# A change to a kernel

A Trainium2 kernel in Tile. Each change is traced through the code before it is run; then its result is given, and at the end why.

## The inputs

From the reference program:

~~~python
kernel_name = 'mk_decoder_preln_d1_seqx_r4_d495e4'
~~~

The reference program's inputs, by name, type and shape:

~~~text
x: float32 [2, 1024, 256]
ctx_1024: float32 [2, 154, 256]
fside_Bx16xSxS2_0: float32 [2, 16, 1024, 154]
mask_Bx16xSxS2_bk1: bool [2, 16, 1024, 154]
L0_attn_w_qkv: float32 [256, 768]
L0_attn_w_out: float32 [512, 256]
L0_attn_alpha: float32 [16]
L0_attn_beta: float32 [16]
L0_xattn_Wq: float32 [256, 1024]
L0_xattn_bq: float32 [1024]
L0_xattn_Wk: float32 [256, 1024]
L0_xattn_bk: float32 [1024]
L0_xattn_Wv: float32 [256, 1024]
L0_xattn_bv: float32 [1024]
L0_xattn_Wo: float32 [1024, 256]
L0_xattn_bo: float32 [256]
L0_ffn_gate_w: float32 [8, 256]
L0_ffn_gate_b: float32 [8]
L0_ffn_w1: float32 [8, 256, 352]
L0_ffn_b1: float32 [8, 352]
L0_ffn_w3: float32 [8, 256, 352]
L0_ffn_b3: float32 [8, 352]
L0_ffn_w2: float32 [8, 352, 256]
L0_ffn_b2: float32 [8, 256]
L0_ffn_sw1: float32 [256, 352]
L0_ffn_sb1: float32 [352]
L0_ffn_sw3: float32 [256, 352]
L0_ffn_sb3: float32 [352]
L0_ffn_sw2: float32 [352, 256]
L0_ffn_sb2: float32 [256]
~~~

## The kernel

This version passes the check below. Parts that the changes do not touch are left out, as marked.

~~~python
from contextlib import ExitStack
import concourse.bass as bass
import concourse.tile as tile
from concourse import mybir
from concourse.masks import make_identity
from concourse._compat import with_exitstack
F32 = mybir.dt.float32
U8 = mybir.dt.uint8
I32 = mybir.dt.int32
AF = mybir.ActivationFunctionType
ALU = mybir.AluOpType
AX = mybir.AxisListType
P = 128
BLK = 512
TPB = BLK // P
LN_EPS = 1e-5
DEN_EPS = 1e-6
MASKED = 2.0**64
FLOOR = 2.0**60
@with_exitstack
def tile_decoder_layer(
    ctx: ExitStack,
# ... lines 23 to 50 left out
):
    nc = tc.nc
    B, T, D = x.shape
    H, SK = fside.shape[1], fside.shape[3]
    E, _, HID = w1.shape
    DK = Wq.shape[1] // H
    ND = D // P
    NBB = T // BLK
    NBLK = B * NBB
    NO = Wq.shape[1] // P
    HG = 4
    KR = SK - P
    HP = 64
    NR = 2 * H
    HCH = [(c * P, min(P, HID - c * P)) for c in range((HID + P - 1) // P)]
    NHC = len(HCH)
    NTOK = B * T
    NB = 2 * NTOK // P + E - 1
    REG = NTOK + 1
    PSUM = bass.MemoryType.PSUM
    const = ctx.enter_context(tc.tile_pool(name="const", bufs=1))
    resid = ctx.enter_context(tc.tile_pool(name="resid", bufs=1))
    small = ctx.enter_context(tc.tile_pool(name="small", bufs=3))
    xnp = ctx.enter_context(tc.tile_pool(name="xn", bufs=2))
    rwp = ctx.enter_context(tc.tile_pool(name="rw", bufs=1))
    xctx = ExitStack()
    xconst = xctx.enter_context(tc.tile_pool(name="xconst", bufs=1))
    ps_mm = ctx.enter_context(tc.tile_pool(name="ps_mm", bufs=3, space=PSUM))
    ps_tp = ctx.enter_context(tc.tile_pool(name="ps_tp", bufs=1, space=PSUM))
    ps_sc = ctx.enter_context(tc.tile_pool(name="ps_sc", bufs=2, space=PSUM))
    turns = [-(10**6)]
    def mm_tile():
        turns[0] += 1
        if turns[0] > 0 and turns[0] % 4 == 0:
            return tp_tile()
        return ps_mm.tile([P, 512], F32, tag="mm", name="mm")
    def tp_tile():
        return ps_tp.tile([P, 512], F32, tag="tp", name="tp")
    def sc_tile():
        return ps_sc.tile([P, 2, 512], F32, tag="sc", name="sc")
    ident = const.tile([P, P], F32, tag="ident", name="ident")
    make_identity(nc, ident)
    xr = [resid.tile([P, TPB, D], F32, tag=f"xr{i}", name=f"xr{i}") for i in range(NBLK)]
    def load_x(blk, parts=1):
        b, r = divmod(blk, NBB)
        n = TPB // parts
        for i in range(parts):
            q0 = r * BLK + i * n * P
            nc.sync.dma_start(
                out=xr[blk][:, i * n : (i + 1) * n, :],
                in_=x[b, q0 : q0 + n * P, :].rearrange("(t p) d -> p t d", p=P),
            )
    load_x(0, 2)
    Wq_sb = xconst.tile([P, ND, NO * P], F32, tag="Wq", name="Wq_sb")
    bq_sb = const.tile([P, NO], F32, tag="bq", name="bq_sb")
    bk_sb = const.tile([P, NO], F32, tag="bk", name="bk_sb")
    bv_sb = const.tile([P, NO], F32, tag="bv", name="bv_sb")
    bo_bc = const.tile([P, D], F32, tag="bo", name="bo_bc")
    iota_f = const.tile([P, NB], F32, tag="iota_f", name="iota_f")
    part_f = const.tile([P, 1], F32, tag="part_f", name="part_f")
    U_sb = const.tile([P, P], F32, tag="U", name="U_sb")
    ones_sb = const.tile([P, P], F32, tag="ones", name="ones_sb")
    gT_sb = const.tile([P, ND, E], F32, tag="gT", name="gT_sb")
    gb_bc = const.tile([P, E], F32, tag="gb", name="gb_bc")
    b1_sb = const.tile([P, NHC, E + 1], F32, tag="b1", name="b1_sb")
    b3_sb = const.tile([P, NHC, E + 1], F32, tag="b3", name="b3_sb")
    kT = xconst.tile([P, NO, B * SK], F32, tag="kT", name="kT")
    v_sb = xconst.tile([P, B, H * DK], F32, tag="v", name="v_sb")
    vr_sb = xconst.tile([P, B, H * DK], F32, tag="vr", name="vr_sb")
# ... lines 120 to 125 left out
    keep = const.tile([P, E * TPB], F32, tag="keep", name="keep")
    keep2 = const.tile([P, E * 2], F32, tag="keep2", name="keep2")
# ... lines 128 to 130 left out
    part_i = const.tile([P, 1], I32, tag="part_i", name="part_i")
    nc.gpsimd.iota(part_i, pattern=[[0, 1]], base=0, channel_multiplier=1)
    nc.vector.tensor_copy(part_f, part_i)
    iota_i = const.tile([P, NB], I32, tag="iota_i", name="iota_i")
    nc.gpsimd.iota(iota_i, pattern=[[1, NB]], base=0, channel_multiplier=0)
    nc.vector.tensor_copy(iota_f, iota_i)
    tok2 = const.tile([P, NTOK // P], F32, tag="tok2", name="tok2")
# ... lines 138 to 142 left out
    halves = const.tile([P, E], F32, tag="halves", name="halves")
    nc.vector.tensor_scalar_mul(halves, iota_f[:, :E], 0.5)
    DX = D + 2
    x_tab = tc.dram_tile([E * REG, DX], F32, name="x_tab")
    y_tab = tc.dram_tile([2 * NTOK + P, D], F32, name="y_tab")
    half = const.tile([P, 1], F32, tag="half", name="half")
    nc.gpsimd.memset(half, -0.5)
    rank = const.tile([P, E], F32, tag="rank", name="rank")
    for e in range(E):
        nc.gpsimd.memset(rank[:, e : e + 1], float(E - e))
    def layernorm_early(blk, lnT):
        src = xr[blk]
        first = blk == 0
        st = small.tile([P, TPB, 6], F32, tag="st", name="st")
        mv = small.tile([P, TPB, 2], F32, tag="mv", name="mv")
        rstd = small.tile([P, TPB], F32, tag="rstd", name="rstd")
        nmr = small.tile([P, TPB], F32, tag="nmr", name="nmr")
# ... lines 160 to 170 left out
        xn = xnp.tile([P, TPB, DX], F32, tag="xn", name="xn")
# ... lines 172 to 194 left out
    def layernorm(blk, lnT, xn, t0=0, nt=TPB):
        src = xr[blk]
        tiles = range(t0, t0 + nt)
        st = small.tile([P, TPB, 6], F32, tag="st", name="st")
        mv = small.tile([P, TPB, 2], F32, tag="mv", name="mv")
# ... lines 200 to 204 left out
        rstd = small.tile([P, TPB], F32, tag="rstd", name="rstd")
        some = slice(t0, t0 + nt)
# ... lines 207 to 230 left out
    def ln_tiles(blk):
        return (
            resid.tile([P, ND, BLK], F32, tag=f"lnT{blk}", name=f"lnT{blk}"),
            xnp.tile([P, TPB, DX], F32, tag="xn", name="xn"),
        )
    def lnT_tile(blk):
        return resid.tile([P, ND, BLK], F32, tag=f"lnT{blk}", name=f"lnT{blk}")
    lnTq = {}
    kw = xctx.enter_context(tc.tile_pool(name="kw", bufs=1))
    bctx = ExitStack()
    def pool(name, bufs, **kw_):
        return bctx.enter_context(
            tc.tile_pool(name=name, bufs=bufs, reuse_waits="tile", **kw_)
        )
# ... lines 245 to 249 left out
    lp = linear.enter_context(tc.tile_pool(name="lp", bufs=2, side="right"))
    weights = ExitStack()
    wk = weights.enter_context(tc.tile_pool(name="wk", bufs=1, side="right"))
    ab = kw.tile([NR, 1], F32, tag="ab", name="ab")
    nc.sync.dma_start(out=ab, in_=alpha_beta)
    wqkv_sb = kw.tile([P, ND, 3 * D], F32, tag="wqkv", name="wqkv_sb")
    nc.sync.dma_start(out=wqkv_sb, in_=w_qkv.rearrange("(c p) o -> p c o", p=P))
    load_x(1)
    ctxT_sb = wk.tile([P, ND, B * SK], F32, tag="ctxT", name="ctxT_sb")
    nc.sync.dma_start(out=ctxT_sb, in_=ctxT.rearrange("(c p) k -> p c k", p=P))
    nc.sync.dma_start(out=bk_sb, in_=bk)
    Wk_sb = wk.tile([P, ND, NO * P], F32, tag="Wk", name="Wk_sb")
    nc.sync.dma_start(out=Wk_sb, in_=Wk.rearrange("(c p) o -> p c o", p=P))
    Wv_sb = wk.tile([P, ND, H * DK], F32, tag="Wv", name="Wv_sb")
    nc.sync.dma_start(out=Wv_sb, in_=Wv.rearrange("(c p) o -> p c o", p=P))
    wout_sb = kw.tile([P, 2 * ND, D], F32, tag="wout", name="wout_sb")
    nc.sync.dma_start(out=wout_sb, in_=w_out.rearrange("(c p) o -> p c o", p=P))
    for blk in range(2, NBLK):
# ... lines 268 to 277 left out
    HD = D // H
    NX = 2 * ND
    TG = P // NR
    TQ = BLK // TG
    sel = kw.tile([P, NX, NR], F32, tag="sel", name="sel")
    selT = kw.tile([P, NX * P], F32, tag="selT", name="selT")
    decay = kw.tile([P, NX], F32, tag="decay", name="decay")
    def rows_of(j):
        return slice(j * NR, (j + 1) * NR)
    def make_selT(j):
        st = selT[rows_of(j), :]
        nc.gpsimd.memset(st, 1.0)
        nc.gpsimd.affine_select(
            out=st, in_=st, compare_op=ALU.is_ge, fill=0.0, base=0,
            pattern=[[1, NX * P]], channel_multiplier=-HD,
        )
        nc.gpsimd.affine_select(
            out=st, in_=st, compare_op=ALU.is_ge, fill=0.0, base=HD - 1,
            pattern=[[-1, NX * P]], channel_multiplier=HD,
        )
    def make_sel():
        nc.gpsimd.memset(sel, 1.0)
        nc.gpsimd.affine_select(
            out=sel, in_=sel, compare_op=ALU.is_ge, fill=0.0, base=0,
            pattern=[[P, NX], [-HD, NR]], channel_multiplier=1,
        )
        nc.gpsimd.affine_select(
            out=sel, in_=sel, compare_op=ALU.is_ge, fill=0.0, base=HD - 1,
            pattern=[[-P, NX], [HD, NR]], channel_multiplier=-1,
        )
# ... lines 308 to 320 left out
    ctx2 = wk.tile([P, ND, B, KR], F32, tag="ctx2", name="ctx2")
    v2 = wk.tile([B * KR, H * DK], F32, tag="v2", name="v2")
    nbk = wk.tile([P, NO], F32, tag="nbk", name="nbk")
    def prepare_kv():
        for b in range(B):
            nc.gpsimd.tensor_copy(ctx2[:, :, b, :], ctxT_sb[:, :, b * SK + P : (b + 1) * SK])
        nc.gpsimd.memset(vr_sb, 0.0)
        nc.gpsimd.tensor_scalar(nbk, bk_sb, -1.0 / (MASKED * float(DK) ** 0.5), None, ALU.mult)
    def keys(o):
        ps = mm_tile()
        for c in range(ND):
            nc.tensor.matmul(
                ps[:, : B * SK], lhsT=Wk_sb[:, c, o * P : (o + 1) * P],
                rhs=ctxT_sb[:, c, :], start=(c == 0), stop=(c == ND - 1),
            )
        nc.scalar.activation(
            kT[:, o, :], ps[:, : B * SK], AF.Identity, bias=nbk[:, o : o + 1],
            scale=-1.0 / (MASKED * float(DK) ** 0.5),
        )
    def vals(b, n0):
        ps = mm_tile()
        for c in range(ND):
            nc.tensor.matmul(
                ps, lhsT=ctxT_sb[:, c, b * SK : b * SK + P],
                rhs=Wv_sb[:, c, n0 : n0 + 512],
                start=(c == 0), stop=(c == ND - 1),
            )
        nc.scalar.copy(v_sb[:, b, n0 : n0 + 512], ps)
# ... lines 349 to 366 left out
    def bias_rows():
        b_rows = wk.tile([E + 1, 2 * HID], F32, tag="brow", name="b_rows")
        for i, bt in enumerate((b1_sb, b3_sb)):
            tp = mm_tile()
            for c, (h0, hn) in enumerate(HCH):
                nc.tensor.transpose(
                    tp[: E + 1, h0 : h0 + hn], bt[:hn, c, :], ident[:hn, :hn]
                )
            nc.scalar.copy(b_rows[:, i * HID : (i + 1) * HID], tp[: E + 1, :HID])
        nc.sync.dma_start(out=b_tab, in_=b_rows)
    later = []
    mapped = []
    state = [
        lp.tile([P, 2, NX], F32, tag=f"state{b}", name=f"state{b}", bufs=1) for b in range(B)
    ]
    class Linear:
        def __init__(self, blk):
            self.blk = blk
            self.b, self.r = divmod(blk, NBB)
            self.k, self.q, self.rks = {}, {}, {}
        def begin(self):
            self.num = lp.tile([P, NX, BLK], F32, tag="num", name="num", bufs=1)
            self.rden = lp.tile([P, TQ], F32, tag="rden", name="rden", bufs=1)
        def project(self, o):
            ps = mm_tile()
            for c in range(ND):
                nc.tensor.matmul(
                    ps, lhsT=wqkv_sb[:, c, o * P : (o + 1) * P], rhs=lnTa[self.blk][:, c, :],
                    start=(c == 0), stop=(c == ND - 1),
                )
            return ps
        def make(self, what, c):
            dst = lp.tile([P, BLK], F32, tag=what, name=what)
            getattr(self, what)[c] = dst
            ps = self.project(c + (ND if what == "k" else 0))
            e = lp.tile([P, BLK], F32, tag="e", name="e")
            nc.scalar.activation(e, ps, AF.Exp)
            nc.scalar.activation(dst, ps, AF.Relu)
            mapped.append(
                lambda: nc.vector.scalar_tensor_tensor(dst, e, 1.0, dst, ALU.min, ALU.add)
            )
        def make_v(self, c):
            ps = self.project(2 * ND + c)
            k = self.k[c]
            later.append(lambda: nc.vector.tensor_tensor(k, ps, k, ALU.mult))
        def scan(self, kv, c, f, out, data):
            xi = f * ND + c
            at = state[self.b][:, kv, xi : xi + 1]
            nc.vector.tensor_tensor_scan(
                out, decay[:, xi : xi + 1].to_broadcast([P, BLK]), data,
                at if self.r else 0.0, ALU.mult, ALU.add,
            )
            if self.r < NBB - 1:
                nc.vector.tensor_copy(at, out[:, BLK - 1 :])
        def scan_k(self, c, f):
            self.rks[c, f] = lp.tile([P, BLK], F32, tag="rks", name="rks", bufs=4)
            self.scan(0, c, f, self.rks[c, f], self.k[c])
        def times_q(self, c, f):
            nc.vector.tensor_tensor(self.rks[c, f], self.rks[c, f], self.q[c], ALU.mult)
        def scan_kv(self, c, f):
            self.scan(1, c, f, self.num[:, f * ND + c, :], self.k[c])
        def num_q(self, c, f):
            n = self.num[:, f * ND + c, :]
            nc.vector.tensor_tensor(n, n, self.q[c], ALU.mult)
# ... lines 431 to 441 left out
            def take():
                nc.vector.tensor_scalar_max(self.rden, den[:, :TQ], DEN_EPS)
                nc.vector.reciprocal(self.rden, self.rden)
# ... lines 445 to 461 left out
        def result(self, t0):
            ps = mm_tile()
            po = ps.rearrange("p (t d) -> p t d", d=D)
            for i in range(2):
                at = (t0 + i) * P
                for xi in range(NX):
                    nc.tensor.matmul(
                        po[:, i, :], lhsT=self.num[:, xi, at : at + P],
                        rhs=wout_sb[:, xi, :], start=(xi == 0), stop=(xi == NX - 1),
                    )
            dst = xr[self.blk][:, t0 : t0 + 2, :]
            later.append(lambda: nc.vector.tensor_tensor(dst, po, dst, ALU.add))
# ... lines 474 to 512 left out
    def take_later():
        for take in mapped + later:
            take()
        mapped.clear()
        later.clear()
# ... lines 518 to 520 left out
    NT = NTOK // P
    book = rwp.tile([P, 3 * NT * E], F32, tag="book", name="book")
    hot = book[:, : 2 * NT * E].rearrange("p (i t e) -> p i t e", i=2, e=E)
    pos = book[:, 2 * NT * E :].rearrange("p (t e) -> p t e", e=E)
    zero = book[:, :DX]
    def add_bo(blk):
        nc.gpsimd.tensor_tensor(
            xr[blk], xr[blk], bo_bc.unsqueeze(1).to_broadcast([P, TPB, D]), ALU.add
        )
    def query_norm(blk):
        lnTq[blk] = lnT_tile(blk)
        yield from layernorm_early(blk, lnTq[blk])
        add_bo(blk)
# ... lines 534 to 539 left out
    with region:
        L = [Linear(blk) for blk in range(NBLK)]
# ... lines 542 to 608 left out
        xq = xnp.tile([P, TPB, DX], F32, tag="xn", name="xn")
# ... lines 610 to 626 left out
    HL = HID - (NHC - 1) * P
    O3, O2 = ND * HID, 2 * ND * HID
    WROW = O2 + NHC * D
# ... lines 630 to 644 left out
    def router(part, blk, lnT, xn, t0, nt):
        tiles = range(t0, t0 + nt)
# ... lines 647 to 653 left out
        lg3 = lg[:, : nt * E].rearrange("p (t e) -> p t e", e=E)
        def wide(ap):
            return ap.unsqueeze(2).to_broadcast([P, nt, E])
        def row(ap):
            return ap.unsqueeze(1).to_broadcast([P, nt, E])
        def both(ap):
            return ap.unsqueeze(1).to_broadcast([P, 2, nt, E])
        m = small.tile([P, nt], F32, tag=f"rm{nt}", name="rm")
        sc = small.tile([P, nt, E], F32, tag=f"rsc{nt}", name="rsc", bufs=2)
        bi = small.tile([P, nt, E], F32, tag=f"rbi{nt}", name="rbi", bufs=2)
        eq = small.tile([P, nt, E], F32, tag=f"req{nt}", name="req", bufs=2)
        m2 = small.tile([P, 2, nt], F32, tag=f"rm2{nt}", name="rm2")
        eq2 = small.tile([P, 2, nt, E], F32, tag=f"req2{nt}", name="req2", bufs=2)
# ... lines 667 to 676 left out
        some = slice(t0, t0 + nt)
# ... lines 678 to 688 left out
        ch = small.tile([P, E, nt], F32, tag=f"rc{nt}", name="rc", bufs=2)
        cc = small.tile([P, E, nt], F32, tag=f"rcc{nt}", name="rcc", bufs=2)
# ... lines 691 to 697 left out
        nc.vector.tensor_reduce(xn[:, some, D + 1], eq, AX.X, ALU.add)
        nc.gpsimd.tensor_copy(xn[:, some, D], tok2[:, ts])
        yield
        pp = mm_tile()
# ... lines 702 to 705 left out
        nc.tensor.matmul(
            pp[:, : nt * E], lhsT=ones_sb, rhs=cc.rearrange("p e t -> p (e t)"),
            start=False, stop=True,
        )
        pt = mm_tile()
        nc.tensor.matmul(pt[:, :E], lhsT=ones_sb, rhs=cc[:, :, nt - 1], start=True, stop=True)
        yield
        nc.vector.tensor_tensor(
            pos[:, ts, :], pp[:, : nt * E].rearrange("p (e t) -> p t e", e=E),
            row(carry[part]), ALU.add,
        )
        nc.vector.tensor_tensor(eq2, hot[:, :, ts, :], both(pos[:, ts, :]), ALU.mult)
        nc.vector.tensor_reduce(m2, eq2, AX.X, ALU.add)
        nc.vector.tensor_copy(slot[:, :, ts], m2)
        nc.vector.tensor_tensor(carry[part + 1], pt[:, :E], carry[part], ALU.add)
        yield
        for t in tiles:
            for i in range(2):
                at = blk * TPB + t
                nc.gpsimd.memset(gap_t, 0.0)
                put = nc.gpsimd.indirect_dma_start(
                    out=x_tab, in_=xn[:, t, :], in_offset=None,
                    out_offset=bass.IndirectOffsetOnAxis(ap=slot[:, i, at : at + 1], axis=0),
                ).ins
                for other in puts:
                    tc.declare_no_dep(put, other, reason="rows of x_tab are written once")
                puts.append(put)
            if t == t0:
                nc.vector.tensor_tensor(eq2, hot[:, :, ts, :], both(sc), ALU.mult)
                nc.vector.tensor_reduce(gate[:, :, ts], eq2, AX.X, ALU.add)
            yield
    puts = []
    gap_t = rwp.tile([P, 1], F32, tag="gap", name="gap_t")
    NT = NTOK // P
    gate = rwp.tile([P, 2, NT], F32, tag="gate", name="gate")
    slot = rwp.tile([P, 2, NT], I32, tag="slot", name="slot")
    carry = [rwp.tile([P, E], F32, tag=f"carry{i}", name=f"carry{i}") for i in range(NBLK + 2)]
    nc.vector.tensor_scalar(carry[0], iota_f[:, :E], float(REG), 1.0, ALU.mult, ALU.add)
    def shared_weights(pool):
        Ws = pool.tile([P, WROW], F32, tag="Ws", name="Ws_sb", bufs=1)
        load_expert(Ws, sw1, sw3, sw2, b2[E : E + 1, :])
        return Ws
    def store(blk, t):
        b, r = divmod(blk, NBB)
        q0 = r * BLK + t * P
        nc.sync.dma_start(out=out[b, q0 : q0 + P, :], in_=xr[blk][:, t, :])
    def shared_expert(blk, pool, Ws_sb, then=None):
        lnT = lnT3[blk][0]
        h_sb = pool.tile([P, NHC, BLK], F32, tag="h", name="h_sb")
        nc.gpsimd.memset(h_sb[HL : HL + 1, NHC - 1, :], 1.0)
        gated = []
        def gate_all():
            for to, of in gated:
                nc.scalar.activation(to, of, AF.Silu)
            gated.clear()
        for c, (h0, hn) in enumerate(HCH):
# ... lines 762 to 772 left out
            a = pool.tile([P, BLK], F32, tag="a", name="a", bufs=2)
# ... lines 774 to 779 left out
            )
            gated.append((h_sb[:hn, c, :], a[:hn, :]))
            if c == NHC - 1:
                gate_all()
# ... lines 784 to 799 left out
    lnT3 = [None] * NBLK
    NG = H // HG
    with bctx:
        ss = [pbz.tile([P, HG, SK], F32, tag=f"s{i}", name=f"s{i}") for i in range(5)]
        srs = [pbz.tile([P, 2, HP], F32, tag=f"sr{i}", name=f"sr{i}") for i in range(6)]
        for t_ in srs:
            nc.gpsimd.memset(t_, 0.0)
        class Group:
            def __init__(self, blk, g):
                self.blk, self.b, self.g = blk, blk // NBB, g
                self.qT, self.fs, self.mk = [], [], []
            def load(self, t):
                q0 = (self.blk % NBB) * BLK + t * P
                for tiles, name, src in ((self.fs, "fs", fside), (self.mk, "mk", mask)):
                    dst = pbf.tile([P, HG, SK], src.dtype, tag=name, name=name)
                    nc.sync.dma_start(
                        out=dst,
                        in_=src[
                            self.b, HG * self.g : HG * (self.g + 1), q0 : q0 + P, :
                        ].rearrange("h p k -> p h k"),
                    )
                    tiles.append(dst)
            def q_proj(self, pair):
                o = 2 * self.g + pair
# ... lines 824 to 829 left out
                def take():
                    qT = pbq.tile([P, BLK], F32, tag="qT", name="qT")
                    nc.scalar.activation(qT, ps, AF.Identity, bias=bq_sb[:, o : o + 1])
                    self.qT.append(qT)
                return take
            def turn(self, t, s, sr):
                if t == 0:
                    self.pT = pbp.tile([P, HG + 1, BLK], F32, tag="pT", name="pT")
# ... lines 838 to 853 left out
            def values(self):
# ... lines 855 to 873 left out
                def take(pair):
                    oT = pbo[0].tile([P, BLK], F32, tag="oT", name="oT")
                    o = 2 * self.g + pair
                    nc.scalar.activation(oT, pss[pair], AF.Identity, bias=bv_sb[:, o : o + 1])
                    oTs[self.blk].append(oT)
                return take
        def score(gr, t):
            sc = sc_tile()
            for pair in range(2):
                for par in range(2):
                    rows = slice(par * DK, (par + 1) * DK)
                    nc.tensor.matmul(
                        sc[:, par, pair * SK : (pair + 1) * SK],
                        lhsT=gr.qT[pair][rows, t * P : (t + 1) * P],
                        rhs=kT[rows, 2 * gr.g + pair, gr.b * SK : (gr.b + 1) * SK],
                        start=True, stop=True,
                    )
            return sc
        def weigh(gr, t, sc, s):
            begun = nc.vector.tensor_tensor(
                s[:, :, :SK].rearrange("p (pair par) k -> p par pair k", par=2),
                sc[:, :, : 2 * SK].rearrange("p par (pair k) -> p par pair k", pair=2),
                gr.fs[t].rearrange("p (pair par) k -> p par pair k", par=2),
                ALU.mult,
            ).ins
            turn_is.append(begun.name)
        def hide(gr, t, s):
            nm = small.tile([P, HG], F32, tag="nm", name="nm")
            for j in range(HG):
                nc.vector.tensor_tensor_reduce(
                    s[:, j, :], s[:, j, :], gr.mk[t][:, j, :], MASKED, FLOOR,
                    ALU.add, ALU.min, nm[:, j : j + 1],
                )
            return nm
        def power(s, nm):
            sums = small.tile([P, HG], F32, tag="sums", name="sums")
            for j in range(HG):
                nc.scalar.activation(
                    s[:, j, :SK], s[:, j, :SK], AF.Exp, bias=nm[:, j : j + 1], scale=-1.0,
                    accum_out=sums[:, j : j + 1],
                )
            return sums
        def divide(s, sr, sums):
            nc.vector.reciprocal(sums, sums)
            nc.gpsimd.tensor_tensor(
                s[:, :, :P], s[:, :, :P], sums.unsqueeze(2).to_broadcast([P, HG, P]), ALU.mult
            )
            nc.gpsimd.tensor_tensor(
                sr[:, :, : 2 * KR].rearrange("p a (h k) -> p a h k", h=2),
                s[:, :, P:SK].rearrange("p (a h) k -> p a h k", a=2),
                sums.rearrange("p (a h) -> p a h", a=2).unsqueeze(3).to_broadcast([P, 2, 2, KR]),
                ALU.mult,
            )
        def project_out(blk, t):
            ps = mm_tile()
            for o in range(NO):
                nc.tensor.matmul(
                    ps[:, :D], lhsT=oTs[blk][o][:, t * P : (t + 1) * P], rhs=Wo_sb[0][:, o, :],
                    start=(o == 0), stop=(o == NO - 1),
                )
            def take():
                dst = xr[blk][:, t, :]
                nc.vector.tensor_tensor(dst, ps[:, :D], dst, ALU.add)
            return take
        parts = [(blk, 0, TPB) for blk in range(NBLK - 1)]
        parts += [(NBLK - 1, 0, 2), (NBLK - 1, 2, 2)]
        def finish(part):
            blk, t0, nt = parts[part]
            if t0 == 0:
                lnT3[blk] = ln_tiles(blk)
            yield from layernorm(blk, *lnT3[blk], t0, nt)
            yield from router(part, blk, *lnT3[blk], t0, nt)
        oTs = [[] for _ in range(NBLK)]
        groups = [Group(blk, g) for blk in range(NBLK) for g in range(NG)]
        steps = [(gr, t) for gr in groups for t in range(TPB)]
        N = len(steps)
        LEAD = 4
        for gr, t in steps[:LEAD]:
            gr.load(t)
        sc, sums = {}, {}
        behind = []
        open_ = []
        side = []
        def linear_rest():
            for blk in range(1, NBLK):
                yield from second if blk == 1 else L[blk].pieces()
                if blk == NBLK - 1:
                    yield
                    take_later()
                    linear.close()
                yield from query_norm(blk)
        pbo, Wo_sb = [], []
        def rest_of_kv():
# ... lines 967 to 979 left out
            pbw = bctx.enter_context(tc.tile_pool(name="pbw", bufs=1))
            Wo_sb.append(pbw.tile([P, NO, D], F32, tag="Wo", name="Wo_sb"))
            nc.sync.dma_start(out=Wo_sb[0], in_=Wo.rearrange("(c p) o -> p c o", p=P))
        def other_norms():
            for blk in range(2, NBLK):
                yield from ln[blk]
        ZR = 4
        def clear_table():
# ... lines 988 to 994 left out
            for dst, src in with_zeros:
                fill = nc.sync.dma_start(out=dst, in_=src).ins
                tc.add_manual_dep(
# ... lines 998 to 1005 left out
        def ahead():
            side[:] = [p for p in side if next(p, side) is not side]
        def on(pieces, how_many=99):
            for _ in range(how_many):
                next(pieces, None)
# ... lines 1011 to 1017 left out
        with region:
# ... lines 1019 to 1021 left out
            for n in range(N + 6):
# ... lines 1023 to 1050 left out
                if t == 3 and 0 < i <= len(groups):
                    gv = groups[i - 1]
                    take = gv.values()
                    take(0)
                    behind.append(lambda take=take: take(1))
                    if gv.g == NG - 1:
                        open_ += [(gv.blk, u) for u in range(TPB)]
                ahead()
                if n == N - TPB:
                    hb = ctx.enter_context(tc.tile_pool(name="hb", bufs=2, side="right"))
                    Ws_sb = shared_weights(hb)
                    dense = [
                        shared_expert(blk, hb, Ws_sb, store if blk >= 2 else None)
                        for blk in range(NBLK)
                    ]
                if N <= n < N + NHC:
                    on(dense[0], 1)
                elif n >= N:
                    ahead()
# ... lines 1070 to 1073 left out
            for take in behind:
                take()
            while side:
                ahead()
            def project_out_of(blk, u):
                project_out(blk, u)()
                yield
            turns[0] = 0
            late = [finish(NBLK - 1), finish(NBLK)]
            wo = (None for of in open_ for _ in project_out_of(*of))
            for which, pieces in (
                (wo, 1), (late[0], 1), (wo, 1), (late[0], 3), (wo, 1),
                (late[0], 1), (late[1], 1), (late[0], 1), (late[1], 1), (late[0], 3),
                (dense[1], 1), (late[1], 2), (dense[1], 1), (late[1], 1), (late[0], 1),
                (late[1], 2), (late[0], 2), (late[1], 2), (dense[1], 1), (dense[0], 1),
                (late[1], 1), (late[0], 1), (late[1], 3),
                (dense[0], 1), (dense[1], 2), (dense[2], 1),
            ):
                on(which, pieces)
    xctx.close()
    wpool = ctx.enter_context(tc.tile_pool(name="wf", bufs=1))
    W_sb = wpool.tile([P, E, WROW], F32, tag="W", name="W_sb")
    for e in range(E):
        load_expert(W_sb[:, e, :], w1[e], w3[e], w2[e], b2[e : e + 1, :])
    b13 = wpool.tile([P, E, 2 * HID], F32, tag="b13", name="b13")
# ... lines 1099 to 1102 left out
    tab = ctx.enter_context(tc.tile_pool(name="tab", bufs=1))
    mpool = ctx.enter_context(tc.tile_pool(name="moe", bufs=3))
    def tab_tile(shape, name, dtype=F32):
        return tab.tile(shape, dtype, tag=name, name=name)
    first = carry[0]
    cnt = tab_tile([P, E], "cnt")
    nc.vector.tensor_tensor(cnt, carry[NBLK + 1], first, ALU.subtract)
    steps = tab_tile([P, E, NT], "steps")
    nc.vector.tensor_scalar_mul(steps[:, 0, :], iota_f[:, :NT], float(P))
    more = tab_tile([P, E, NT], "more")
    nc.vector.tensor_tensor(
        more, cnt.unsqueeze(2).to_broadcast([P, E, NT]),
        steps[:, 0, :].unsqueeze(1).to_broadcast([P, E, NT]), ALU.is_gt,
    )
    nblk = tab_tile([P, E], "nblk")
    nc.vector.tensor_reduce(nblk, more, AX.X, ALU.add)
    bend = tab_tile([P, E], "bend")
    nc.vector.tensor_tensor_scan(
        bend, ones_sb[:, :E], nblk, 0.0, ALU.mult, ALU.add
    )
    bbeg = tab_tile([P, E], "bbeg")
    nc.vector.tensor_tensor(bbeg, bend, nblk, ALU.subtract)
    past = tab_tile([P, NB, E - 1], "past")
    nc.vector.tensor_tensor(
        past, iota_f.unsqueeze(2).to_broadcast([P, NB, E - 1]),
        bend[:, : E - 1].unsqueeze(1).to_broadcast([P, NB, E - 1]), ALU.is_ge,
    )
    eidx = tab_tile([P, NB], "eidx")
    nc.vector.tensor_reduce(eidx, past, AX.X, ALU.add)
    eidx_i = tab_tile([P, NB], "eidx_i", I32)
    nc.vector.tensor_copy(eidx_i, eidx)
    def of_block(val, name):
        d = tab_tile([P, E - 1], name + "d")
        nc.vector.tensor_tensor(d, val[:, 1:], val[:, : E - 1], ALU.subtract)
        pr = tab_tile([P, NB, E - 1], "ofb")
        nc.vector.tensor_tensor(
            pr, past, d.unsqueeze(1).to_broadcast([P, NB, E - 1]), ALU.mult
        )
        r = tab_tile([P, NB], name)
        nc.vector.tensor_reduce(r, pr, AX.X, ALU.add)
        nc.vector.tensor_tensor(r, r, val[:, 0:1].to_broadcast([P, NB]), ALU.add)
        return r
    shift = tab_tile([P, E], "shift")
    nc.vector.scalar_tensor_tensor(shift, bbeg, -float(P), first, ALU.mult, ALU.add)
    rows_f = of_block(shift, "rows")
    nc.vector.scalar_tensor_tensor(rows_f, iota_f, float(P), rows_f, ALU.mult, ALU.add)
    nc.vector.tensor_tensor(rows_f, rows_f, part_f.to_broadcast([P, NB]), ALU.add)
    last = tab_tile([P, E], "last")
    nc.vector.tensor_scalar_add(last, carry[NBLK + 1], -1.0)
    last_f = of_block(last, "lastb")
    beyond = tab_tile([P, NB], "beyond")
    nc.vector.tensor_tensor(beyond, rows_f, last_f, ALU.is_gt)
    nc.vector.tensor_tensor(rows_f, rows_f, last_f, ALU.min)
    rows = tab_tile([P, NB], "rows_i", I32)
    nc.vector.tensor_copy(rows, rows_f)
    away = tab_tile([P, 1], "away")
    nc.vector.tensor_scalar_add(away, part_f, float(2 * NTOK))
    nc.vector.tensor_scalar_mul(beyond, beyond, float(4 * NTOK))
    HW_ = NHC * P
    hs = [tab_tile([P, HW_], f"hs{i}") for i in range(4)]
    for t_ in hs:
        nc.gpsimd.memset(t_[:, HID:], 0.0)
        nc.gpsimd.memset(t_[:, HID : HID + 1], 1.0)
    class Slots:
        def __init__(self, i):
            self.i = i
        def fetch(self):
            i = self.i
            self.xb = mpool.tile([P, DX], F32, tag="xb", name="xb", bufs=6)
            get = nc.gpsimd.indirect_dma_start(
                out=self.xb, out_offset=None, in_=x_tab,
                in_offset=bass.IndirectOffsetOnAxis(ap=rows[:, i : i + 1], axis=0),
            ).ins
            for put in puts:
                tc.add_manual_dep(
                    get, put.name,
                    mybir.DependencyInfo(
                        mybir.DependencyClass.Sync, mybir.DependencyReason.DATA
                    ),
                    reason="any row of x_tab",
                )
        def turn_in(self):
# ... lines 1185 to 1196 left out
            self.xT = mpool.tile([P, ND, P], F32, tag="xT", name="xT")
            nc.scalar.copy(self.xT.rearrange("p c q -> p (c q)"), tp[:, : ND * P])
        def up(self):
# ... lines 1200 to 1209 left out
            self.a = a = mpool.tile([P, 2, HID], F32, tag="ea", name="ea", bufs=2)
# ... lines 1211 to 1215 left out
        def gate_up(self):
            self.h = hs[self.i % len(hs)]
            nc.scalar.activation(self.h[:, :HID], self.a[:, 0, :], AF.Silu)
        def turn_hidden(self):
# ... lines 1220 to 1225 left out
            self.hT = mpool.tile([P, NHC, P], F32, tag="hT", name="hT", bufs=2)
            nc.vector.tensor_copy(self.hT.rearrange("p c q -> p (c q)"), tp[:, :HW_])
            to_f = mpool.tile([P, 1], F32, tag="to_f", name="to_f")
# ... lines 1229 to 1231 left out
            )
            nc.vector.tensor_tensor(to_f, to_f, beyond[:, i : i + 1], ALU.add)
            self.to = mpool.tile([P, 1], I32, tag="to", name="to")
            nc.vector.tensor_tensor(self.to, to_f, away, ALU.min)
        def down(self):
            po = mm_tile()
            for c, (h0, hn) in enumerate(HCH):
                kn = hn + 1 if c == NHC - 1 else hn
                nc.tensor.matmul(
                    po[:, :D], lhsT=self.hT[:kn, c, :],
                    rhs=W_sb[
                        :kn, bass.ds(self.ev, 1), O2 + c * D : O2 + (c + 1) * D
                    ].rearrange("p a d -> p (a d)"),
                    start=(c == 0), stop=(c == NHC - 1),
                )
            y = mpool.tile([P, D], F32, tag="y", name="y", bufs=2)
            nc.scalar.copy(y, po[:, :D])
            nc.gpsimd.indirect_dma_start(
                out=y_tab, in_=y, in_offset=None,
                out_offset=bass.IndirectOffsetOnAxis(ap=self.to[:, 0:1], axis=0),
            )
    num = tab_tile([P, 2, NT, E], "num")
    nc.vector.tensor_tensor(
        num, hot,
        iota_f[:, :E].unsqueeze(1).unsqueeze(1).to_broadcast([P, 2, NT, E]), ALU.mult,
    )
    who = tab_tile([P, 2, NT], "who")
    nc.vector.tensor_reduce(who, num, AX.X, ALU.add)
    swap = tab_tile([P, 2, NT], "swap")
    nc.vector.tensor_tensor(swap[:, 0], who[:, 0], who[:, 1], ALU.is_gt)
    nc.vector.tensor_scalar(swap[:, 1], swap[:, 0], -1.0, 1.0, ALU.mult, ALU.add)
    by = tab_tile([P, 2, NT], "by")
    other = tab_tile([P, NT], "other")
    for i in range(2):
        nc.vector.tensor_tensor(by[:, i], gate[:, 0], swap[:, 1 - i], ALU.mult)
        nc.vector.tensor_tensor(other, gate[:, 1], swap[:, i], ALU.mult)
        nc.vector.tensor_tensor(by[:, i], by[:, i], other, ALU.add)
    def combine():
        tiles = [(blk, t) for blk in (2, 3, 0, 1) for t in range(TPB)]
        yts = {}
        for blk, t in tiles:
            at = blk * TPB + t
            yt = yts[blk, t] = W_sb[:, at // 2, (at % 2) * 2 * D : (at % 2 + 1) * 2 * D].rearrange(
                "p (i d) -> p i d", i=2
            )
            nc.sync.dma_start(
                out=yt,
                in_=y_tab[2 * P * at : 2 * P * (at + 1), :].rearrange("(p i) d -> p i d", i=2),
            )
        for blk, t in tiles:
            at = blk * TPB + t
            for i in range(2):
                nc.vector.scalar_tensor_tensor(
                    xr[blk][:, t, :], yts[blk, t][:, i, :], by[:, i, at : at + 1],
                    xr[blk][:, t, :], ALU.mult, ALU.add,
                )
            if blk < 2:
                store(blk, t)
            yield
    back = combine()
    ENGINES = {
        mybir.EngineType.PE, mybir.EngineType.DVE,
        mybir.EngineType.Activation, mybir.EngineType.Pool,
    }
    def routed(blocks, fill=None):
        n = len(blocks)
        for k in blocks[:3]:
            k.fetch()
        for k in blocks[:2]:
            k.turn_in()
        for i in range(n + 2):
            if i + 3 < n:
                blocks[i + 3].fetch()
            if i >= 2:
                blocks[i - 2].turn_hidden()
            if i < n:
                blocks[i].up()
            if i + 2 < n:
                blocks[i + 2].turn_in()
            if i < n:
                blocks[i].gate_up()
            elif fill:
                next(fill)
            if i >= 2:
                blocks[i - 2].down()
    NF = NB - (E - 1) // 2
    ends_i = tab_tile([P, 1], "ends_i", I32)
    nc.vector.tensor_copy(ends_i, bend[:, E - 1 :])
    used = nc.values_load(
        ends_i[0:1, 0:1], engines=list(ENGINES), min_val=0, max_val=NB,
        skip_runtime_bounds_check_because="a sum of counts of blocks",
    )
    with tc.manual_schedule(engines=ENGINES):
        routed([Slots(i) for i in range(NF)], dense[2])
    with tc.If(used > NF):
        with tc.manual_schedule(engines=ENGINES):
            routed([Slots(i) for i in range(NF, NB)])
    with tc.manual_schedule(engines=ENGINES):
        for blk, some in zip((3, 2, 3, 3, 2, 3, 3), (2, 3, 2, 3, 3, 2, 1)):
            next(dense[blk])
            on(back, some)
def _arrays(i):
    import numpy as np
    a = {n: np.asarray(v) for n, v in i.items()}
    D = a["x"].shape[2]
    def cols(v):
        return v.reshape(-1, 128).T
    def shared(name):
        v = a["L0_ffn_" + name]
        return np.concatenate([v, a["L0_ffn_s" + name][None]])
    return [
        ("x", a["x"]),
        ("ctxT", a["ctx_1024"].reshape(-1, D).T),
        ("fside", a["fside_Bx16xSxS2_0"]),
        ("mask", a["mask_Bx16xSxS2_bk1"]),
        ("w_qkv", a["L0_attn_w_qkv"]),
        ("w_out", a["L0_attn_w_out"]),
        ("alpha_beta", np.concatenate([a["L0_attn_alpha"], a["L0_attn_beta"]])[:, None]),
        ("Wq", a["L0_xattn_Wq"]),
        ("bq", cols(a["L0_xattn_bq"])),
        ("Wk", a["L0_xattn_Wk"]),
        ("bk", cols(a["L0_xattn_bk"])),
        ("Wv", a["L0_xattn_Wv"]),
        ("bv", a["L0_xattn_bv"]),
        ("Wo", a["L0_xattn_Wo"]),
        ("bo", a["L0_xattn_bo"]),
        ("gate_wT", a["L0_ffn_gate_w"].T),
        ("gate_b", a["L0_ffn_gate_b"]),
        ("w1", a["L0_ffn_w1"]),
        ("b1", shared("b1").T),
        ("w3", a["L0_ffn_w3"]),
        ("b3", shared("b3").T),
        ("w2", a["L0_ffn_w2"]),
        ("b2", shared("b2")),
        ("sw1", a["L0_ffn_sw1"]),
        ("sw3", a["L0_ffn_sw3"]),
        ("sw2", a["L0_ffn_sw2"]),
    ]
def kernel(**inputs):
# ... lines 1371 to 1375 left out
    for name, v in _arrays(inputs):
        v = np.ascontiguousarray(v)
        arrays[f"in_{name}"] = v
        args.append(
            nc.dram_tensor(f"in_{name}", v.shape, mybir.dt.from_np(v.dtype), kind="ExternalInput").ap()
        )
    shape = tuple(np.shape(inputs["x"]))
    args.append(nc.dram_tensor("out", shape, F32, kind="ExternalOutput").ap())
# ... lines 1384 to 1388 left out
~~~

## The check

Each version is built for the chip and then run in the instruction-level simulator with its race detector on. The run must end, and the outputs must be finite and agree with the reference within bounds. A version can fail by a data race, a semaphore race, a deadlock, NaN or inf, wrong values, a read of memory that it has not written, or a refusal by the build. The simulator fills memory that was never written with NaN and refuses most reads of bytes that still belong to an earlier tile. Tile gives a tile its slot at its first write; tiles of one tag take their slots in the order in which the code first writes them, while other ready work may be reordered; a deadlock over slots is found when the kernel is built.

## Change 1, to the kernel above

~~~diff
--- before.py
+++ after.py
@@ -719,22 +719,29 @@
         nc.vector.tensor_copy(slot[:, :, ts], m2)
         nc.vector.tensor_tensor(carry[part + 1], pt[:, :E], carry[part], ALU.add)
         yield
+        def scatter(t, i):
+            at = blk * TPB + t
+            nc.gpsimd.memset(gap_t, 0.0)
+            put = nc.gpsimd.indirect_dma_start(
+                out=x_tab, in_=xn[:, t, :], in_offset=None,
+                out_offset=bass.IndirectOffsetOnAxis(ap=slot[:, i, at : at + 1], axis=0),
+            ).ins
+            for other in puts:
+                tc.declare_no_dep(put, other, reason="rows of x_tab are written once")
+            puts.append(put)
         for t in tiles:
             for i in range(2):
-                at = blk * TPB + t
-                nc.gpsimd.memset(gap_t, 0.0)
-                put = nc.gpsimd.indirect_dma_start(
-                    out=x_tab, in_=xn[:, t, :], in_offset=None,
-                    out_offset=bass.IndirectOffsetOnAxis(ap=slot[:, i, at : at + 1], axis=0),
-                ).ins
-                for other in puts:
-                    tc.declare_no_dep(put, other, reason="rows of x_tab are written once")
-                puts.append(put)
+                scatters.append(lambda t=t, i=i: scatter(t, i))
             if t == t0:
                 nc.vector.tensor_tensor(eq2, hot[:, :, ts, :], both(sc), ALU.mult)
                 nc.vector.tensor_reduce(gate[:, :, ts], eq2, AX.X, ALU.add)
             yield
     puts = []
+    scatters = []
+    def put_rows(how_many=99):
+        for go in scatters[:how_many]:
+            go()
+        del scatters[:how_many]
     gap_t = rwp.tile([P, 1], F32, tag="gap", name="gap_t")
     NT = NTOK // P
     gate = rwp.tile([P, 2, NT], F32, tag="gate", name="gate")
@@ -797,6 +804,68 @@
                 then(blk, t)
             if t % 2 == 1:
                 yield
+    def block_table(pool):
+        def tab_tile(shape, name, dtype=F32):
+            return pool.tile(shape, dtype, tag=name, name=name)
+        first = carry[0]
+        cnt = tab_tile([P, E], "cnt")
+        nc.vector.tensor_tensor(cnt, carry[NBLK + 1], first, ALU.subtract)
+        steps = tab_tile([P, E, NT], "steps")
+        nc.vector.tensor_scalar_mul(steps[:, 0, :], iota_f[:, :NT], float(P))
+        more = tab_tile([P, E, NT], "ofb")
+        nc.vector.tensor_tensor(
+            more, cnt.unsqueeze(2).to_broadcast([P, E, NT]),
+            steps[:, 0, :].unsqueeze(1).to_broadcast([P, E, NT]), ALU.is_gt,
+        )
+        nblk = tab_tile([P, E], "nblk")
+        nc.vector.tensor_reduce(nblk, more, AX.X, ALU.add)
+        bend = tab_tile([P, E], "bend")
+        nc.vector.tensor_tensor_scan(
+            bend, ones_sb[:, :E], nblk, 0.0, ALU.mult, ALU.add
+        )
+        bbeg = tab_tile([P, E], "bbeg")
+        nc.vector.tensor_tensor(bbeg, bend, nblk, ALU.subtract)
+        past = tab_tile([P, NB, E - 1], "past")
+        nc.vector.tensor_tensor(
+            past, iota_f.unsqueeze(2).to_broadcast([P, NB, E - 1]),
+            bend[:, : E - 1].unsqueeze(1).to_broadcast([P, NB, E - 1]), ALU.is_ge,
+        )
+        eidx = tab_tile([P, NB], "eidx")
+        nc.vector.tensor_reduce(eidx, past, AX.X, ALU.add)
+        eidx_i = tab_tile([P, NB], "eidx_i", I32)
+        nc.vector.tensor_copy(eidx_i, eidx)
+        def of_block(val, name):
+            d = tab_tile([P, E - 1], name + "d")
+            nc.vector.tensor_tensor(d, val[:, 1:], val[:, : E - 1], ALU.subtract)
+            pr = tab_tile([P, NB, E - 1], "ofb")
+            nc.vector.tensor_tensor(
+                pr, past, d.unsqueeze(1).to_broadcast([P, NB, E - 1]), ALU.mult
+            )
+            r = tab_tile([P, NB], name)
+            nc.vector.tensor_reduce(r, pr, AX.X, ALU.add)
+            nc.vector.tensor_tensor(r, r, val[:, 0:1].to_broadcast([P, NB]), ALU.add)
+            return r
+        shift = tab_tile([P, E], "shift")
+        nc.vector.scalar_tensor_tensor(shift, bbeg, -float(P), first, ALU.mult, ALU.add)
+        rows_f = of_block(shift, "rows")
+        nc.vector.scalar_tensor_tensor(rows_f, iota_f, float(P), rows_f, ALU.mult, ALU.add)
+        nc.vector.tensor_tensor(rows_f, rows_f, part_f.to_broadcast([P, NB]), ALU.add)
+        last = tab_tile([P, E], "last")
+        nc.vector.tensor_scalar_add(last, carry[NBLK + 1], -1.0)
+        last_f = of_block(last, "lastb")
+        beyond = tab_tile([P, NB], "beyond")
+        nc.vector.tensor_tensor(beyond, rows_f, last_f, ALU.is_gt)
+        nc.vector.tensor_tensor(rows_f, rows_f, last_f, ALU.min)
+        rows = tab_tile([P, NB], "rows_i", I32)
+        nc.vector.tensor_copy(rows, rows_f)
+        away = tab_tile([P, 1], "away")
+        nc.vector.tensor_scalar_add(away, part_f, float(2 * NTOK))
+        nc.vector.tensor_scalar_mul(beyond, beyond, float(4 * NTOK))
+        ends_i = tab_tile([P, 1], "ends_i", I32)
+        nc.vector.tensor_copy(ends_i, bend[:, E - 1 :])
+        of_blocks.extend((rows, eidx, eidx_i, beyond, away, ends_i))
+        yield
+    of_blocks = []
     lnT3 = [None] * NBLK
     NG = H // HG
     with bctx:
@@ -1071,6 +1140,8 @@
                     sums[n] = power(s, nm)
                 if n - 1 in sums:
                     divide(ss[(n - 1) % len(ss)], srs[(n - 1) % len(srs)], sums.pop(n - 1))
+                if n < N:
+                    put_rows()
             for take in behind:
                 take()
             while side:
@@ -1081,15 +1152,20 @@
             turns[0] = 0
             late = [finish(NBLK - 1), finish(NBLK)]
             wo = (None for of in open_ for _ in project_out_of(*of))
+            put_rows(6)
+            on(wo, 1)
+            on(late[0], 1)
+            tabs = ctx.enter_context(tc.tile_pool(name="tabs", bufs=1, side="right"))
             for which, pieces in (
-                (wo, 1), (late[0], 1), (wo, 1), (late[0], 3), (wo, 1),
+                (late[0], 1), (wo, 1), (late[0], 2), (wo, 1),
                 (late[0], 1), (late[1], 1), (late[0], 1), (late[1], 1), (late[0], 3),
                 (dense[1], 1), (late[1], 2), (dense[1], 1), (late[1], 1), (late[0], 1),
                 (late[1], 2), (late[0], 2), (late[1], 2), (dense[1], 1), (dense[0], 1),
-                (late[1], 1), (late[0], 1), (late[1], 3),
-                (dense[0], 1), (dense[1], 2), (dense[2], 1),
+                (late[1], 1), (late[0], 1), (late[1], 1), (block_table(tabs), 1), (late[1], 2),
+                (dense[0], 1), (dense[1], 2),
             ):
                 on(which, pieces)
+                put_rows()
     xctx.close()
     wpool = ctx.enter_context(tc.tile_pool(name="wf", bufs=1))
     W_sb = wpool.tile([P, E, WROW], F32, tag="W", name="W_sb")
@@ -1104,60 +1180,7 @@
     mpool = ctx.enter_context(tc.tile_pool(name="moe", bufs=3))
     def tab_tile(shape, name, dtype=F32):
         return tab.tile(shape, dtype, tag=name, name=name)
-    first = carry[0]
-    cnt = tab_tile([P, E], "cnt")
-    nc.vector.tensor_tensor(cnt, carry[NBLK + 1], first, ALU.subtract)
-    steps = tab_tile([P, E, NT], "steps")
-    nc.vector.tensor_scalar_mul(steps[:, 0, :], iota_f[:, :NT], float(P))
-    more = tab_tile([P, E, NT], "more")
-    nc.vector.tensor_tensor(
-        more, cnt.unsqueeze(2).to_broadcast([P, E, NT]),
-        steps[:, 0, :].unsqueeze(1).to_broadcast([P, E, NT]), ALU.is_gt,
-    )
-    nblk = tab_tile([P, E], "nblk")
-    nc.vector.tensor_reduce(nblk, more, AX.X, ALU.add)
-    bend = tab_tile([P, E], "bend")
-    nc.vector.tensor_tensor_scan(
-        bend, ones_sb[:, :E], nblk, 0.0, ALU.mult, ALU.add
-    )
-    bbeg = tab_tile([P, E], "bbeg")
-    nc.vector.tensor_tensor(bbeg, bend, nblk, ALU.subtract)
-    past = tab_tile([P, NB, E - 1], "past")
-    nc.vector.tensor_tensor(
-        past, iota_f.unsqueeze(2).to_broadcast([P, NB, E - 1]),
-        bend[:, : E - 1].unsqueeze(1).to_broadcast([P, NB, E - 1]), ALU.is_ge,
-    )
-    eidx = tab_tile([P, NB], "eidx")
-    nc.vector.tensor_reduce(eidx, past, AX.X, ALU.add)
-    eidx_i = tab_tile([P, NB], "eidx_i", I32)
-    nc.vector.tensor_copy(eidx_i, eidx)
-    def of_block(val, name):
-        d = tab_tile([P, E - 1], name + "d")
-        nc.vector.tensor_tensor(d, val[:, 1:], val[:, : E - 1], ALU.subtract)
-        pr = tab_tile([P, NB, E - 1], "ofb")
-        nc.vector.tensor_tensor(
-            pr, past, d.unsqueeze(1).to_broadcast([P, NB, E - 1]), ALU.mult
-        )
-        r = tab_tile([P, NB], name)
-        nc.vector.tensor_reduce(r, pr, AX.X, ALU.add)
-        nc.vector.tensor_tensor(r, r, val[:, 0:1].to_broadcast([P, NB]), ALU.add)
-        return r
-    shift = tab_tile([P, E], "shift")
-    nc.vector.scalar_tensor_tensor(shift, bbeg, -float(P), first, ALU.mult, ALU.add)
-    rows_f = of_block(shift, "rows")
-    nc.vector.scalar_tensor_tensor(rows_f, iota_f, float(P), rows_f, ALU.mult, ALU.add)
-    nc.vector.tensor_tensor(rows_f, rows_f, part_f.to_broadcast([P, NB]), ALU.add)
-    last = tab_tile([P, E], "last")
-    nc.vector.tensor_scalar_add(last, carry[NBLK + 1], -1.0)
-    last_f = of_block(last, "lastb")
-    beyond = tab_tile([P, NB], "beyond")
-    nc.vector.tensor_tensor(beyond, rows_f, last_f, ALU.is_gt)
-    nc.vector.tensor_tensor(rows_f, rows_f, last_f, ALU.min)
-    rows = tab_tile([P, NB], "rows_i", I32)
-    nc.vector.tensor_copy(rows, rows_f)
-    away = tab_tile([P, 1], "away")
-    nc.vector.tensor_scalar_add(away, part_f, float(2 * NTOK))
-    nc.vector.tensor_scalar_mul(beyond, beyond, float(4 * NTOK))
+    rows, eidx, eidx_i, beyond, away, ends_i = of_blocks
     HW_ = NHC * P
     hs = [tab_tile([P, HW_], f"hs{i}") for i in range(4)]
     for t_ in hs:
@@ -1250,22 +1273,23 @@
                 out=y_tab, in_=y, in_offset=None,
                 out_offset=bass.IndirectOffsetOnAxis(ap=self.to[:, 0:1], axis=0),
             )
-    num = tab_tile([P, 2, NT, E], "num")
-    nc.vector.tensor_tensor(
-        num, hot,
-        iota_f[:, :E].unsqueeze(1).unsqueeze(1).to_broadcast([P, 2, NT, E]), ALU.mult,
-    )
-    who = tab_tile([P, 2, NT], "who")
-    nc.vector.tensor_reduce(who, num, AX.X, ALU.add)
-    swap = tab_tile([P, 2, NT], "swap")
-    nc.vector.tensor_tensor(swap[:, 0], who[:, 0], who[:, 1], ALU.is_gt)
-    nc.vector.tensor_scalar(swap[:, 1], swap[:, 0], -1.0, 1.0, ALU.mult, ALU.add)
     by = tab_tile([P, 2, NT], "by")
-    other = tab_tile([P, NT], "other")
-    for i in range(2):
-        nc.vector.tensor_tensor(by[:, i], gate[:, 0], swap[:, 1 - i], ALU.mult)
-        nc.vector.tensor_tensor(other, gate[:, 1], swap[:, i], ALU.mult)
-        nc.vector.tensor_tensor(by[:, i], by[:, i], other, ALU.add)
+    def weigh_rows():
+        num = tab_tile([P, 2, NT, E], "num")
+        nc.vector.tensor_tensor(
+            num, hot,
+            iota_f[:, :E].unsqueeze(1).unsqueeze(1).to_broadcast([P, 2, NT, E]), ALU.mult,
+        )
+        who = tab_tile([P, 2, NT], "who")
+        nc.vector.tensor_reduce(who, num, AX.X, ALU.add)
+        swap = tab_tile([P, 2, NT], "swap")
+        nc.vector.tensor_tensor(swap[:, 0], who[:, 0], who[:, 1], ALU.is_gt)
+        nc.vector.tensor_scalar(swap[:, 1], swap[:, 0], -1.0, 1.0, ALU.mult, ALU.add)
+        other = tab_tile([P, NT], "other")
+        for i in range(2):
+            nc.vector.tensor_tensor(by[:, i], gate[:, 0], swap[:, 1 - i], ALU.mult)
+            nc.vector.tensor_tensor(other, gate[:, 1], swap[:, i], ALU.mult)
+            nc.vector.tensor_tensor(by[:, i], by[:, i], other, ALU.add)
     def combine():
         tiles = [(blk, t) for blk in (2, 3, 0, 1) for t in range(TPB)]
         yts = {}
@@ -1314,9 +1338,9 @@
                 next(fill)
             if i >= 2:
                 blocks[i - 2].down()
+            if fill and i == 4:
+                weigh_rows()
     NF = NB - (E - 1) // 2
-    ends_i = tab_tile([P, 1], "ends_i", I32)
-    nc.vector.tensor_copy(ends_i, bend[:, E - 1 :])
     used = nc.values_load(
         ends_i[0:1, 0:1], engines=list(ENGINES), min_val=0, max_val=NB,
         skip_runtime_bounds_check_because="a sum of counts of blocks",
@@ -1327,7 +1351,7 @@
         with tc.manual_schedule(engines=ENGINES):
             routed([Slots(i) for i in range(NF, NB)])
     with tc.manual_schedule(engines=ENGINES):
-        for blk, some in zip((3, 2, 3, 3, 2, 3, 3), (2, 3, 2, 3, 3, 2, 1)):
+        for blk, some in zip((2, 3, 3, 2, 3, 2, 3, 3), (0, 2, 2, 3, 3, 3, 3, 0)):
             next(dense[blk])
             on(back, some)
 def _arrays(i):
~~~

### Trace

1. The hunks in order.
 - `router`: the indirect DMA moves into `scatter(t, i)`, queued in `scatters`. It touches `xn`, `slot`, `gap_t`, `x_tab` and `puts`.
 - `put_rows`: runs and deletes the first `how_many` queued closures.
 - `block_table(pool)`: the row tables become a generator; `more` takes tag `ofb`; results go to `of_blocks`.
 - Main loop: `if n < N: put_rows()`.
 - Tail: `put_rows(6)`, one `wo`, one `late[0]`, pool `tabs` on the right side, a reordered list, and `put_rows()` after each entry. `dense[2]` leaves the list.
 - After `xctx.close()`: the tables are unpacked from `of_blocks`.
 - `weigh_rows`: builds `by` at `i == 4` of the first `routed`.
 - `ends_i` moves into `block_table`.
 - The final zip is new.

2. Names in the closures. `lambda t=t, i=i: scatter(t, i)` binds the loop values. `scatter` takes `blk` and `xn` from its own `router` call, so parts do not mix. `del scatters[:how_many]` mutates and does not rebind. Every name resolves when called.

3. Sizes. `lnT3` and `carry` use `NBLK`. `combine` names blocks 2, 3, 0, 1, so NBLK is 4 and NT is 16. `po` splits 512 columns into two tiles of D, so D is 256. `yts` indexes `W_sb[:, at // 2]` up to 7, so E is at least 8; E = 8 gives NB = 32 + 7 = 39. `dense[1]` gets 1+1+1+2 = 5 pieces, which fits NHC = 3 plus two more pieces.

4. Can a queued scatter read an `xn` tile whose slot has passed on? Tag `xn` has two slots. While `n < N`, the queue empties at the end of the same iteration. For n from N onward, block 2's scatters may gather: 4 tiles × 2 = 8 at most from that part. `put_rows(6)` issues six, leaving two. Then `on(late[0], 1)` calls `ln_tiles(3)`, which can write one new `xn` tile. Block 2's tile is the newest before it, so the new one takes the other slot. The two left are issued by `put_rows()` after the next `late[0]` piece. `late[1]` reuses `lnT3[3]` and brings no third tile. The tail closes. In the loop, the exact iteration of each `query_norm` tile depends on left-out lines; the delay there is less than one iteration.

5. Are a queued scatter's operands overwritten? `slot[:, :, ts]` and `xn[:, some, ...]` are written only for the part's own tiles. Parts 3 and 4 use tiles 0–1 and 2–3 of one `xn`, disjoint. Tile orders the DMA's reads after those writes. Closed.

6. Are all puts present before the gathers? The last entry `(dense[1], 2)` is followed by `put_rows()` with 99. `fetch` runs after that and adds a Sync dependency for each of `puts`. The Trainium skill's DMA page says a later DMA is not ordered behind an earlier one's writes by queue, so this wait is what matters; it covers every put.

7. Pieces of the late parts. `late[0]` before: 1+3+1+1+3+1+2+1 = 13. After: 1, then 1+2+1+1+3+1+2+1 = 12, in all 13. `late[1]` before: 1+1+2+1+2+2+1+3 = 13. After: 1+1+2+1+2+2+1+1 = 11, the table, then 2. All 13 are kept.

8. Does `block_table` read `carry[5]` before it is written? Part 4 writes `carry[part + 1]` = `carry[5]`, followed by a yield and two tile pieces. The old 13 calls had to reach the second tile piece to scatter every row. So the carry piece is call 11 at the latest, and 11 calls precede the table. `cnt` and `last` read a written tile. Closed by the split of `(late[1], 3)` into 1 and 2.

9. Does moving one `wo` behind a second `late[0]` piece break the normalisation? Three `wo` calls must finish block 3, so at most tiles 1, 2, 3 remain and the first call does tile 1. `late[0]` needs only tiles 0 and 1. The third call still precedes `late[1]`. Order kept.

10. PSUM slots: `project_out_of` takes its tile at once, and the router reads `pp` and `pt` in the following piece. The swap puts one `wo` tile one piece later against three `mm` slots and one `tp`. The layernorm's and router's early tiles are left out, so a full occupancy count cannot be written; `project_out_of` itself leaves nothing open. Moving `dense[2]`'s first piece also shifts `turns`. Printed `down` reads its tile in the same call, so there the shift changes only which slot is used.

11. Table tiles. `ofb` has one slot and three tiles: `more` is 8·16·4 = 512 bytes, each `pr` 39·7·4 = 1092. `more` is reduced into `nblk` before the first `pr` is written, and that `pr` is reduced before the second. Its tag takes the larger size. `rowsd`, `lastbd`, `rows`, `lastb`, `rows_i` and `last` are distinct. Operands are the former ones: `carry`, `iota_f`, `part_f` and `ones_sb`, in `rwp` and `const`, which stay open. All are VectorE operations on SBUF.

12. Does `tabs` survive `xctx.close()`? It is entered in `ctx`, on the right, as `hb` is. Its tables total only a few KiB per partition, but they now coexist with the attention pools. Those pools are partly left out, so the limit cannot be totalled.

13. `dense[2]`: formerly 1 + 2 + 2 pieces, now 2 (at i = n and n+1) + 3, again 5. `dense[3]` has 5. No `next` passes the end by the count of step 3. `dense[2]`'s third piece comes before `dense[3]` starts, so the two-slot `a` tag is not interleaved between two unfinished `gated` lists.

14. Do block 2 and 3 stores follow their adds? Trips: dense 2, back 0; dense 3, back (2,0),(2,1); dense 3, back (2,2),(2,3); dense 2 stores tiles 0–1, back (3,0)–(3,2); dense 3, back (3,3),(0,0),(0,1); dense 2 stores tiles 2–3, back three; dense 3 stores 0–1, back three; dense 3 stores 2–3. The sum 0+2+2+3+3+3+3+0 is 16 tiles. Every store follows its adds.

15. `by`: `if fill and i == 4` fires once, in the call with `dense[2]`, since the loop runs to NF + 1 with NF = 36. All of `by` is written there, from `hot` and `gate`, long finished. `combine` reads it afterwards. The second `routed` has no fill.

16. Unpacked names: printed later code uses `rows`, `beyond`, `away` and `ends_i`, all returned; `eidx` and `eidx_i` are returned for the left-out methods. The name `steps` no longer shadows the loop's list.

17. Weighing. No printed line yields a fault. The riskiest new access is the early read of `carry[NBLK + 1]`, closed by the eleven `late[1]` pieces before `block_table`; next is the deferred read of `xn`, closed in the tail by `put_rows(6)` and the following `put_rows()`. Residual risks are SBUF space for `tabs` and slot order in left-out lines. The forecast is a pass.

Verdict before the run: it passes the check (chance of passing: 80 in 100).

### Result

The version passed the check.

## Why change 1 passed

A near version deadlocked:

~~~text
DeadlockException: Deadlock detected!
Tile a_6099 (needed by I-6100, InstActivation from kernel.py::781) is waiting for a slot of tag 'a' (without tag= or offset=, a tile's tag is its name) of pool 'hb' (bufs=2); all of that tag's slots are held by a_5919, a_5947.
Tile sc_6132 (needed by I-6133, InstMatmult from kernel.py::776) is waiting for a slot of tag 'sc' (without tag= or offset=, a tile's tag is its name) of pool 'ps_sc' (bufs=2); all of that tag's slots are held by sc_6094, sc_6102.
If the tiles on a line above must be live at the same time, raise bufs= for their tag or give some of them another tag.
  line 1408, in kernel: with tile.TileContext(nc) as tc:
~~~

From that version to this one:

~~~diff
--- before.py
+++ after.py
@@ -1352,5 +1352,5 @@
             routed([Slots(i) for i in range(NF, NB)])
     with tc.manual_schedule(engines=ENGINES):
-        for blk, some in zip((3, 3, 2, 2, 3, 2, 3, 3), (0, 2, 2, 3, 3, 3, 3, 0)):
+        for blk, some in zip((2, 3, 3, 2, 3, 2, 3, 3), (0, 2, 2, 3, 3, 3, 3, 0)):
             next(dense[blk])
             on(back, some)
~~~

The order of the two unfinished shared experts holds it up. `dense[2]` has had two pieces as `fill` in `routed`, and tag `a` of pool `hb` has `bufs=2`. In the printed lines each of its first two pieces takes `a = pool.tile(...)` and only appends to `gated`. The Silu that reads these tiles stands in `gate_all`, whose one printed call, `if c == NHC - 1: gate_all()`, is in the third piece. The passing zip starts with blk 2, so that piece comes before `dense[3]` takes any `a`.

The near version began `(3, 3, 2, ...)`. Its message shows `a_6099` waiting while `a_5919` and `a_5947` hold both slots: likely `dense[3]`'s first tile against `dense[2]`'s two. `sc_6132`, likely `dense[2]`'s third piece, then waits on `sc_6094` and `sc_6102`, likely `dense[3]`'s, which cannot be drained without an `a` tile. The cycle is closed under `tc.manual_schedule`, and the build stops, so nothing reaches a chip.

The deciding rule comes from the code and the message: a slot is free only after its tile's last access, and here that access, the Silu's read, is issued behind the waiter. The third chunk needs an `a` of its own before that printed call, so one of the two must be read earlier, in left-out lines; the near version's deadlock shows that this is not in the first two pieces.

The trace in hindsight. The forecast was right. Step 13 decided it: "`dense[2]`'s third piece comes before `dense[3]` starts" is what the near version breaks. Step 17 ranked the `carry[NBLK + 1]` read riskiest and left this order out.

Step 10 is likely false in "Moving `dense[2]`'s first piece also shifts `turns`": the message puts tag `sc` at the shared expert's matmul, and `sc_tile` does not touch `turns`.

The counts recompute: 13 pieces for each late part, eleven before the table, 16 tiles combined, NF 36 if E is 8.

Step 4's "Block 2's tile is the newest before it", step 9's remaining `wo` tiles and step 3's E rested on left-out lines or a guess. The pass settles the space doubt of step 12 and the PSUM slot doubt of step 10 for the build.

To carry over. When generators that defer the read of a pooled tile to a later piece are reordered under a manual schedule, count the tiles each unfinished one still holds, and where they fill the tag's `bufs`, check that the reading piece comes before another generator takes that tag.
